# Gated attention and mixture-of-experts feed-forward with split fp16 weights

A Trainium2 kernel in raw Bass, and a series of changes to it. Each change is traced through the code, then its result is given.

The feed-forward stage normalises 4096 token rows, routes each to two of eight experts, and runs shared and routed work in items of 256 rows. The tensor engine multiplies, the scalar engine does tanh and the fp16 high halves, the vector engine does the gating, most low halves and the routing, gpsimd takes the low halves of the first three split units, builds some of the one-hots and gathers rows, and SP moves data. In the first feed-forward, each expert's fp32 weights are split between items into an fp16 high half and an fp16 low half of 64 times the weight. The raw words of experts 7 to 2 are staged in the slots of `g.wf` that experts two lower will fill, and experts 1 and 0 come through two piece buffers. Counting semaphores order it all: `split_hi` and `split_lo` rise once per split unit, and `slots_ok`, `lanes_ok`, `tiles_ok` and `inv_ok` order the routing tables.

## The inputs

The reference program's inputs, by name, type and shape:

~~~text
L0_attn_x: float32 [8, 512, 256]
L0_attn_norm_w: float32 [256]
L0_attn_W_v: float32 [256, 256]
L0_attn_W_a: float32 [4352, 256]
L0_attn_W_out: float32 [256, 256]
L0_ffn_router_w: float32 [8, 256]
L0_ffn_experts_bias: float32 [8]
L0_ffn_w1: float32 [8, 256, 512]
L0_ffn_w3: float32 [8, 256, 512]
L0_ffn_w2: float32 [8, 512, 256]
L0_ffn_sw1: float32 [1, 256, 512]
L0_ffn_sw3: float32 [1, 256, 512]
L0_ffn_sw2: float32 [1, 512, 256]
~~~

## The kernel

This version passes the check below. Parts that the changes do not touch are left out, as marked.

~~~python
from contextlib import ExitStack
import concourse.bass as bass
from concourse import mybir
F32 = mybir.dt.float32
F16 = mybir.dt.float16
I32 = mybir.dt.int32
U32 = mybir.dt.uint32
ALU = mybir.AluOpType
ACT = mybir.ActivationFunctionType
AX = mybir.AxisListType
P = 128
BATCH, TIME, D = 8, 512, 256
STEPS = P // BATCH
TILES = TIME // STEPS
KD = D // P
HID = 512
HC = HID // P
NE = 8
ITEM = 256
SHARED = BATCH * TIME // ITEM
SPARSE = 2 * BATCH * TIME // ITEM + NE - 1
HEADS, M = 16, 16
GATE = M * (M + 1)
ROW = GATE + M
WS = 64.0
AS = 4.0
EPS = 1e-5
WEXP = 2 * (2 * KD * HID + HC * D)
# ... lines 29 to 31 left out
KEPT = 2
GATHERS = 12
ROUND = 8
SLOT_TILES = SPARSE * ITEM // P
PAIRS = 2 * TILES
CHUNK = 16
PART = KD * HID
class Core:
    pass
def split_weights_high(act, g, base, raw, parts):
    for n, o_hi in enumerate(parts):
        last = act.activation(g.wf[:, base + o_hi:base + o_hi + PART], raw[:, n * PART:(n + 1) * PART], ACT.Copy, scale=WS)
    return last
def scale_weights(act, raw, parts):
    n = len(parts) * PART
    return act.activation(raw[:, 0:n], raw[:, 0:n], ACT.Copy, scale=WS)
def split_scaled(act, pool, g, base, raw, parts, high):
    for n, o_hi in enumerate(parts):
        w = base + o_hi
        if high:
            last = act.activation(g.wf[:, w:w + PART], raw[:, n * PART:(n + 1) * PART], ACT.Copy)
        else:
            last = pool.tensor_tensor(g.wf[:, w + PART:w + 2 * PART], raw[:, n * PART:(n + 1) * PART],
                                      g.wf[:, w:w + PART], ALU.subtract)
    return last
def split_weights_low(dve, g, base, raw, parts):
    for n, o_hi in enumerate(parts):
        w = base + o_hi
        last = dve.scalar_tensor_tensor(out=g.wf[:, w + PART:w + 2 * PART], in0=raw[:, n * PART:(n + 1) * PART],
                                        scalar=WS, in1=g.wf[:, w:w + PART], op0=ALU.mult, op1=ALU.subtract)
    return last
ALL_PARTS = (O1H, O3H, O2H)
def staged(g, e):
    place = NE - 1 if e == NE else e - 2
    return g.wf[:, place * WEXP:(place + 1) * WEXP].bitcast(F32)
def load_weight(eng, a, e, n, to, done):
    name = ("w1", "w3", "w2")[n]
    src = a["s" + name][0] if e == NE else a[name][e]
    eng.dma_start(to.rearrange("p (k n) -> p k n", n=D if n == 2 else HID),
                  src.rearrange("(k p) n -> p k n", p=P)).then_inc(done, 16)
def load_inputs(nc, g, a):
    with ExitStack() as ctx:
        sem = lambda n: ctx.enter_context(nc.semaphore(n))
# ... lines 75 to 89 left out
        def _(pool):
# ... lines 91 to 99 left out
            pool.memset(g.eps, EPS).then_inc(tri, 1)
            pool.iota(g.iota_i[:, 0:NE], pattern=[[1, NE]], base=0, channel_multiplier=0).then_inc(iotas, 1)
            pool.iota(g.iota_i[:, NE:NE + SHARED], pattern=[[ITEM, SHARED]], base=0, channel_multiplier=0).then_inc(iotas, 1)
            c = NE + SHARED + SPARSE
            pool.iota(g.iota_i[:, NE + SHARED:c], pattern=[[1, SPARSE]], base=0, channel_multiplier=0).then_inc(iotas, 1)
            pool.iota(g.iota_i[:, c:c + TILES], pattern=[[P, TILES]], base=-BATCH * TIME // 2,
                      channel_multiplier=1).then_inc(iotas, 1)
            pool.iota(g.iota_i[:, c + TILES:c + TILES + P], pattern=[[1, P]], base=0, channel_multiplier=0).then_inc(iotas, 1)
            pool.wait_ge(ident_z, 3)
            pool.affine_select(out=g.ident, in_=g.ident, compare_op=ALU.not_equal, fill=1.0, base=0,
# ... lines 110 to 114 left out
        def _(act):
            act.wait_ge(small_in, 16 * (KD + 2))
            act.activation(g.rw[:, 0], g.rw_raw, ACT.Copy, scale=WS).then_inc(consts, 1)
            act.wait_ge(shared_in, 48)
            split_weights_high(act, g, NE * WEXP, staged(g, NE), ALL_PARTS).then_inc(shared_hi, 1)
        @block.vector
        def _(dve):
# ... lines 122 to 134 left out
def tile_statistics(g, dve, t, stat):
    dve.bn_stats(g.stats[:, bass.ds(t * 6, 6)], g.x2[:, bass.ds(t * D, D)]).then_inc(stat, 1)
def mean_and_variance(g, dve, stat):
    dve.wait_ge(stat, TILES)
    for t in range(TILES):
        last = dve.bn_aggr(g.mv3[:, t], g.stats[:, t * 6:(t + 1) * 6])
    last.then_inc(stat, 1)
    dve.wait_ge(stat, TILES + 1)
def refined_rsqrt(dve, out, root, value, eps, tmp, then):
    then(dve.reciprocal(out, root))
    then(dve.tensor_tensor(tmp, out, out, ALU.mult))
    then(dve.scalar_tensor_tensor(out=tmp, in0=value, scalar=eps, in1=tmp, op0=ALU.add, op1=ALU.mult))
    then(dve.tensor_scalar(tmp, tmp, -0.5, 1.5, ALU.mult, ALU.add))
    then(dve.tensor_tensor(out, out, tmp, ALU.mult))
def ffn(nc, g, tag, a, out):
    first, final = a is not None, out is not None
    early = 12 if first else 8
    with ExitStack() as ctx:
        def sem(n):
            return ctx.enter_context(nc.semaphore(f"{tag}_{n}"))
# ... lines 155 to 162 left out
        def temp(n):
            for s in spare:
                if s[1] + n <= s[2]:
                    s[1] += n
                    return s[0][:, s[1] - n:s[1]]
            raise ValueError("no room")
# ... lines 169 to 176 left out
        ediff = temp(32)
        slot_f, slot_a, slot_b = (g.late[:, 9472 + n * PAIRS:9472 + (n + 1) * PAIRS] for n in range(3))
        lane_hot = [v.bitcast(F16).rearrange("p (c l) -> p c l", l=P) for v in (w[:, 0:1024], w[:, 3072:4096])]
        tile_hot = [g.late[:, 8192 + r * 640:8192 + r * 640 + CHUNK * SLOT_TILES // 2].bitcast(F16).rearrange(
# ... lines 181 to 188 left out
        def xn_part(n, l):
            return g.xn16[:, bass.ds(n * 4 * D, 4 * D)].rearrange("p (s l d) -> p s l d", s=2, l=2)[:, :, l]
        (stat, var_ok, std, r_rows, r_t, r_xt, r_hi, r_lo, r_mm, rt, diff_ok, e_ok, member_ok, rank_ok, slots_ok,
         lanes_ok, tiles_ok, inv_ok, tok_ok, xn_saved, t_done, xt_ok, up_done, tanh_ok, s_ok, hid_ok, h_hi, h_lo, dn_done, y_sh, y_sp,
         added) = map(sem, (
             "stat", "var_ok", "std", "r_rows", "r_t", "r_xt", "r_hi", "r_lo", "r_mm", "rt", "diff_ok", "e_ok",
             "member_ok", "rank_ok", "slots_ok", "lanes_ok", "tiles_ok", "inv_ok", "tok_ok", "xn_saved", "t_done", "xt_ok", "up_done",
             "tanh_ok", "s_ok", "hid_ok", "h_hi", "h_lo", "dn_done", "y_sh", "y_sp", "added"))
        if first:
            w_saved, scaled, split_hi, split_lo, new_stat = map(sem, ("w_saved", "scaled", "split_hi", "split_lo", "new_stat"))
            piece_in = [g.raw_in[NE - 1], g.raw_in[NE - 2]]
        else:
            w_back = sem("w_back")
        if final:
            stored = sem("stored")
        rows_sp = [sem("rows_sp0"), sem("rows_sp1")]
        y_out = [sem("y_out0"), sem("y_out1")]
        gat_in = g.gat_in
        def gathers_with(r):
            return len(range(r, PAIRS, GATHERS))
        piece = [w[:, 0:PART], g.late[:, 8192:8192 + PART]]
        n_whole, n_pieces = NE - KEPT, 3 * KEPT
        units = {item: [] for item in range(SHARED)}
        for n in range(n_whole):
            units[(0, 1, 2, 7, 7, 8)[n]].append(("expert", NE - 1 - n))
        for n in range(n_pieces):
            units[(8, 9, 9, 10, 10, 10)[n]].append(("piece", n))
        by_gpsimd = 3
        in_turn = [u for item in range(SHARED) for u in units[item]]
        def unit(u):
            kind, n = u
            if kind == "expert":
                return in_turn.index(u), n * WEXP, staged(g, n), ALL_PARTS
            return in_turn.index(u), (KEPT - 1 - n // 3) * WEXP, piece[n % 2], ALL_PARTS[n % 3:n % 3 + 1]
        slot_f_all = g.late[:, 9472:9472 + SLOT_TILES]
        def tile_one_hot(eng, c, n):
            j = c * CHUNK + n
            t = j % TILES
            return eng.tensor_scalar(tile_hot[c % 2][:, n], g.lanes[:, 0:SLOT_TILES], slot_a[:, j:j + 1],
                                     g.token[:, t:t + 1], ALU.is_equal, ALU.mult)
        block = ctx.enter_context(nc.Block())
        @block.tensor
        def _(pe):
            def transposes(src, bank, done):
                for l in range(2):
                    for k in range(KD):
                        for s in range(2):
                            last = pe.transpose(bank[:, l, k, s * P:(s + 1) * P], src((s * 2 + l) * D + k * P), g.ident16)
                last.then_inc(done, 1)
            def token_rows(n):
                return lambda c: g.xn16[:, bass.ds(n * 4 * D + c, P)]
            def router_rows(n, par):
                pe.wait_ge(r_lo, n + 1)
                if not (isinstance(n, int) and n < 2):
                    pe.wait_ge(r_xt, n - 1)
                transposes(token_rows(n), tbank[par], r_t)
# ... lines 245 to 256 left out
            router_rows(1, 1)
            with pe.Fori(0, SHARED // 2 - 1) as q:
                router(2 * q, 0)
                router_rows(2 * q + 2, 0)
# ... lines 261 to 264 left out
            def ranks():
                pe.wait_ge(member_ok, 1)
                pe.matmul(rp[:, 0:256], g.before, member, start=True, stop=True)
                pe.matmul(rp[:, 256:512], g.ones, member, start=True, stop=True).then_inc(rank_ok, 1)
            def tokens_of_slots(c):
                pe.wait_ge(lanes_ok, c + 1)
# ... lines 271 to 276 left out
            def shared_rows(gi, n):
                if not (isinstance(gi, int) and gi == 0):
                    pe.wait_ge(xt_ok, gi)
                transposes(token_rows(n), tbank[0], t_done)
            def sparse_rows(gi, half, par):
                pe.wait_ge(rows_sp[par], 32 * (half - early // 2) + 32)
                pe.wait_ge(xt_ok, gi)
                transposes(lambda c: rows[par].bitcast(F16)[:, c:c + P], tbank[0], t_done)
# ... lines 285 to 315 left out
            def item(gi, par, wu, wd, rows_next, y_free):
                up(gi, par, 0, wu)
                rows_next()
                if wd is not None:
                    y_free()
                    down(gi - 1, 1 - par, 0, wd)
                up(gi, par, 1, wu)
                if wd is not None:
                    down(gi - 1, 1 - par, 1, wd)
# ... lines 325 to 344 left out
            def load_expert(n, par):
                pe.reg_load(reg[par], g.texp[0:1, bass.ds(n, 1)])
            def expert(par):
                return pe.snap(reg[par], min_val=0, max_val=NE - 1) * WEXP
            pe.wait_ge(slots_ok, 1)
            if first:
                pe.wait_ge(split_lo, len(in_turn))
            else:
                pe.wait_ge(w_back, 16)
# ... lines 354 to 358 left out
                def ahead():
                    sparse_rows(gi + 1, (gi + 1) // 2, 1 - par)
                    load_expert(n + 1, 1 - par)
                item(gi, par, cur, before, ahead, lambda: pe.wait_ge(y_sh, gi - 2))
                before = cur
            with pe.Fori(0, (SPARSE - 5) // 2) as q:
# ... lines 365 to 367 left out
                def ahead_of_even():
                    sparse_rows(gi + 1, q + early // 2 + 2, 0)
                    load_expert(n + 1, 0)
                def ahead_of_odd():
                    sparse_rows(gi + 2, q + early // 2 + 2, 1)
                    load_expert(n + 2, 1)
                item(gi, 1, cur, before, ahead_of_even, lambda: pe.wait_ge(y_sp, n - 2))
                item(gi + 1, 0, expert(0), cur, ahead_of_odd, lambda: pe.wait_ge(y_sp, n - 1))
            n, gi = SPARSE - 2, early + SPARSE - 2
            before, cur = expert(0), expert(1)
            def ahead_of_last():
                sparse_rows(gi + 1, (gi + 1) // 2, 0)
                load_expert(n + 1, 0)
            item(gi, 1, cur, before, ahead_of_last, lambda: pe.wait_ge(y_sp, n - 2))
            last_e = expert(0)
            g0 = gi + 2
            item(gi + 1, 0, last_e, cur, lambda: shared_rows(g0, early), lambda: pe.wait_ge(y_sp, n - 1))
# ... lines 385 to 396 left out
        def _(act):
            act.wait_ge(var_ok, 1)
            act.activation(g.std, g.mv3[:, :, 1], ACT.Sqrt, bias=g.eps, scale=1.0).then_inc(std, 1)
            def router(n, par):
                act.wait_ge(r_t, n + 1)
                if not (isinstance(n, int) and n < 2):
                    act.wait_ge(r_mm, n - 1)
                act.activation(xt[par].rearrange("p l k t -> p (l k t)"), tbank[par].rearrange("p l k t -> p (l k t)"),
                               ACT.Copy).then_inc(r_xt, 1)
            def row_high(n, par):
                act.wait_ge(r_rows, n + 1)
                act.activation(xn_part(n, 0), hid[par].rearrange("p (s d) -> p s d", s=2), ACT.Copy).then_inc(r_hi, 1)
            row_high(0, 0)
            row_high(1, 1)
            router(0, 0)
            row_high(2, 0)
            router(1, 1)
            row_high(3, 1)
            with act.Fori(1, SHARED // 2 - 1) as q:
                router(2 * q, 0)
                row_high(2 * q + 2, 0)
                router(2 * q + 1, 1)
                row_high(2 * q + 3, 1)
            router(SHARED - 2, 0)
            router(SHARED - 1, 1)
            def split(u):
                n, base, raw, parts = unit(u)
                if u[0] == "expert":
                    act.wait_ge(g.raw_in[u[1]], 48)
                    if u[1] + 2 < NE:
                        act.wait_ge(split_lo, in_turn.index(("expert", u[1] + 2)) + 1)
                else:
                    act.wait_ge(piece_in[u[1] % 2], 48 + 16 * (u[1] // 2 + 1))
                    if u[1] % 3 == 0:
                        act.wait_ge(split_lo, in_turn.index(("expert", KEPT - 1 - u[1] // 3 + 2)) + 1)
                if n < by_gpsimd:
                    scale_weights(act, raw, parts).then_inc(scaled, 1)
                    act.wait_ge(scaled, n + 1)
                    split_scaled(act, None, g, base, raw, parts, True).then_inc(split_hi, 1)
                else:
                    split_weights_high(act, g, base, raw, parts).then_inc(split_hi, 1)
            def x_high(gi, par, last_up):
                act.wait_ge(t_done, gi + 1)
                if last_up is not None:
                    act.wait_ge(up_done, last_up)
                act.activation(xt[par].rearrange("p l k t -> p (l k t)"), tbank[0].rearrange("p l k t -> p (l k t)"),
                               ACT.Copy).then_inc(xt_ok, 1)
            def half(gi, par, h):
                m = 2 * gi + h
                act.wait_ge(up_done, m + 1)
                if not (isinstance(gi, int) and gi == 0):
                    act.wait_ge(h_lo, m - 1)
                act.activation(hid[h], gp[:, h], ACT.Tanh, scale=0.5 / WS).then_inc(tanh_ok, 1)
            def hid_high(gi, par, h):
                m = 2 * gi + h
                act.wait_ge(hid_ok, m + 1)
                if not (isinstance(gi, int) and gi < 2):
                    act.wait_ge(dn_done, m - 3)
                act.activation(hb[2 * par + h][:, 0].rearrange("p c t -> p (c t)"), hid[h], ACT.Copy).then_inc(h_hi, 1)
            def item(gi, par, nxt, y_copy):
                half(gi, par, 0)
                if nxt:
                    x_high(gi + 1, 1 - par, None if isinstance(gi, int) and gi == 0 else 2 * gi)
                hid_high(gi, par, 0)
                half(gi, par, 1)
                hid_high(gi, par, 1)
                y_copy()
            def y_stage(gi, par, n, first):
                act.wait_ge(dn_done, 2 * gi + 2)
                if not first:
                    act.wait_ge(y_out[par], first_free(n))
                act.activation(yst[par], yp[:, par], ACT.Copy).then_inc(y_sp, 1)
            def first_free(nh):
                return 16 * nh
            nothing = lambda: None
            x_high(0, 0, None)
            for n in range(2):
                item(n, n, True, nothing)
                for u in units[n] if first else []:
                    split(u)
            act.wait_ge(diff_ok, 1)
            act.activation(ediff, ediff, ACT.Exp).then_inc(e_ok, 1)
            if first:
                for n in range(2, early):
                    item(n, n % 2, True, nothing)
                    for u in units[n]:
                        split(u)
            else:
                with act.Fori(1, early // 2) as q:
                    item(2 * q, 0, True, nothing)
                    item(2 * q + 1, 1, True, nothing)
            gi = early
            item(gi, 0, True, nothing)
            item(gi + 1, 1, True, lambda: y_stage(gi, 0, 0, True))
            item(gi + 2, 0, True, lambda: y_stage(gi + 1, 1, 0, True))
            with act.Fori(0, (SPARSE - 3) // 2) as q:
                b = early + 2 * q + 3
# ... lines 494 to 500 left out
        def _(dve):
# ... lines 502 to 508 left out
            def then(ins):
                ins.then_inc(rt, 1)
                chain[0] += 1
                dve.wait_ge(rt, chain[0])
            dve.wait_ge(std, 1)
            refined_rsqrt(dve, g.rstd, g.std, g.mv3[:, :, 1], EPS, g.ms, then)
            def normalise(n, par):
                for s in range(2):
                    t = 2 * n + s
                    last = dve.tensor_scalar(hid[par][:, s * D:(s + 1) * D], g.x2[:, bass.ds(t * D, D)],
                                             g.mv[:, bass.ds(2 * t, 1)], g.rstd[:, bass.ds(t, 1)], ALU.subtract, ALU.mult)
                last.then_inc(r_rows, 1)
            def row_low(n, par):
                dve.wait_ge(r_hi, n + 1)
                dve.tensor_tensor(xn_part(n, 1), hid[par].rearrange("p (s d) -> p s d", s=2), xn_part(n, 0),
                                  ALU.subtract).then_inc(r_lo, 1)
            normalise(0, 0)
            normalise(1, 1)
# ... lines 527 to 533 left out
            def best_logits():
                dve.wait_ge(r_mm, SHARED)
                then(dve.scalar_tensor_tensor(out=logit3, in0=router_ps.rearrange("p (t e) -> p t e", e=NE), scalar=1.0 / WS,
                                              in1=g.bias.unsqueeze(1).broadcast_to((P, TILES, NE)), op0=ALU.mult, op1=ALU.add))
                for t in range(TILES):
                    last = dve.max(best3[:, t], logit3[:, t])
                then(last)
            def best_experts():
                for t in range(TILES):
                    last = dve.max_index(besti3[:, t], best3[:, t], logit3[:, t])
                then(last)
                dve.tensor_tensor(ediff, best3[:, :, 1], best3[:, :, 0], ALU.subtract).then_inc(diff_ok, 1)
            def members():
                then(dve.tensor_copy(chosen3, besti3[:, :, 0:2].rearrange("p t k -> p k t")))
                iota_e = g.iota[:, 0:NE].unsqueeze(1).broadcast_to((P, TILES, NE))
                for k, oh in ((0, oh0), (1, oh1)):
                    then(dve.tensor_tensor(oh.rearrange("p (t e) -> p t e", e=NE), iota_e,
                                           chosen3[:, k].unsqueeze(2).broadcast_to((P, TILES, NE)), ALU.is_equal))
                dve.tensor_tensor(member, oh0, oh1, ALU.add).then_inc(member_ok, 1)
            def shares():
                dve.wait_ge(e_ok, 1)
                then(dve.tensor_scalar(slot_f[:, 0:TILES], ediff, 1.0, None, ALU.add))
                then(dve.reciprocal(slot_f[:, 32:32 + TILES], slot_f[:, 0:TILES]))
                then(dve.tensor_scalar(g.cw[:, 0:TILES], slot_f[:, 32:32 + TILES], 0.5 / (WS * AS), None, ALU.mult))
                then(dve.tensor_tensor(g.cw[:, TILES:2 * TILES], g.cw[:, 0:TILES], ediff, ALU.mult))
            def counts():
# ... lines 560 to 562 left out
                for e in range(NE):
                    last = dve.tensor_tensor_scan(cum3[:, e], tot3[:, e], prod[:, 0:TILES], 0.0, ALU.add, ALU.add)
                then(last)
                then(dve.tensor_copy(count, cum3[:, :, TILES - 1]))
                fills3 = fills.rearrange("p (e j) -> p e j", e=NE)
                then(dve.tensor_tensor(fills3, count.unsqueeze(2).broadcast_to((P, NE, SHARED)),
                                       g.iota[:, NE:NE + SHARED].unsqueeze(1).broadcast_to((P, NE, SHARED)), ALU.is_gt))
                then(dve.tensor_reduce(ntile, fills3, AX.X, ALU.add))
                then(dve.tensor_tensor_scan(tend, ntile, prod[:, 0:NE], 0.0, ALU.add, ALU.add))
                then(dve.tensor_tensor(count, tend, ntile, ALU.subtract))
            def slots():
                slot3 = slot_of.rearrange("p (t e) -> p t e", e=NE)
                then(dve.tensor_tensor(slot3, cum3.rearrange("p e t -> p t e"), rp[:, 256:512].rearrange("p (t e) -> p t e", e=NE), ALU.subtract))
                then(dve.tensor_tensor(slot3, slot3, rp[:, 0:256].rearrange("p (t e) -> p t e", e=NE), ALU.add))
                then(dve.scalar_tensor_tensor(out=slot3, in0=count.unsqueeze(1).broadcast_to((P, TILES, NE)), scalar=float(ITEM),
                                              in1=slot3, op0=ALU.mult, op1=ALU.add))
                for k, oh in ((0, oh0), (1, oh1)):
                    then(dve.tensor_tensor(prod, oh, slot_of, ALU.mult))
                    then(dve.tensor_reduce(slot_f[:, k * TILES:(k + 1) * TILES], prod.rearrange("p (t e) -> p t e", e=NE), AX.X, ALU.add))
                then(dve.tensor_copy(g.slot, slot_f))
            def tiles():
                passed3 = passed.rearrange("p (n e) -> p n e", e=NE)
                then(dve.tensor_tensor(passed3, g.iota[:, NE + SHARED:].unsqueeze(2).broadcast_to((P, SPARSE, NE)),
                                       tend.unsqueeze(1).broadcast_to((P, SPARSE, NE)), ALU.is_ge))
                then(dve.tensor_reduce(prod[:, 0:SPARSE], passed3, AX.X, ALU.add))
                then(dve.tensor_scalar(g.texp, prod[:, 0:SPARSE], NE - 1.0, None, ALU.min))
            def split(u):
                n, base, raw, parts = unit(u)
                dve.wait_ge(split_hi, n + 1)
                split_weights_low(dve, g, base, raw, parts).then_inc(split_lo, 1)
            def places():
                then(dve.tensor_scalar(slot_a, slot_f, 1.0 / P, 0.5 - 0.5 / P, ALU.mult, ALU.subtract))
                then(dve.tensor_scalar(slot_a, slot_a, 12582912.0, None, ALU.add))
                then(dve.tensor_scalar(slot_a, slot_a, 12582912.0, None, ALU.subtract))
                then(dve.scalar_tensor_tensor(out=slot_b, in0=slot_a, scalar=-float(P), in1=slot_f, op0=ALU.mult, op1=ALU.add))
                dve.engine_nop().then_inc(slots_ok, 1)
            def one_hots(c):
                if c >= 2:
                    dve.wait_ge(inv_ok, c - 1)
                for n in range(CHUNK):
                    j = c * CHUNK + n
                    last = dve.tensor_scalar(lane_hot[c % 2][:, n], g.lanes, slot_b[:, j:j + 1], None, ALU.is_equal)
                    if n % 2 == 0:
                        last = tile_one_hot(dve, c, n)
                last.then_inc(lanes_ok, 1)
            def decode():
                dve.wait_ge(inv_ok, PAIRS // CHUNK)
                then(dve.tensor_scalar(slot_f_all, rp[:, 0:SLOT_TILES], BATCH * TIME / 2.0, None, ALU.add))
                then(dve.tensor_copy(g.tok, slot_f_all))
                dve.engine_nop().then_inc(tok_ok, 1)
            def half(gi, par, h):
                m = 2 * gi + h
                dve.wait_ge(tanh_ok, m + 1)
                dve.scalar_tensor_tensor(out=hid[h], in0=hid[h], scalar=1.0, in1=gp[:, h], op0=ALU.add, op1=ALU.mult).then_inc(s_ok, 1)
                dve.wait_ge(s_ok, m + 1)
                dve.scalar_tensor_tensor(out=hid[h], in0=hid[h], scalar=AS / (2 * WS * WS), in1=up_[:, h],
                                         op0=ALU.mult, op1=ALU.mult).then_inc(hid_ok, 1)
            def hid_low(gi, par, h):
                m = 2 * gi + h
                dve.wait_ge(h_hi, m + 1)
                dve.tensor_tensor(hb[2 * par + h][:, 1].rearrange("p c t -> p (c t)"), hid[h],
                                  hb[2 * par + h][:, 0].rearrange("p c t -> p (c t)"), ALU.subtract).then_inc(h_lo, 1)
            def add_y(gi, n, par):
                dve.wait_ge(dn_done, 2 * gi + 2)
                xs = g.x2[:, bass.ds(n * 2 * D, 2 * D)]
                dve.scalar_tensor_tensor(out=xs, in0=yp[:, par], scalar=0.5 / (WS * AS), in1=xs,
                                         op0=ALU.mult, op1=ALU.add).then_inc(y_sh, 1)
            def item(gi, par, add, extra=(None, None)):
                half(gi, par, 0)
                hid_low(gi, par, 0)
                if extra[0]:
                    extra[0]()
                half(gi, par, 1)
                hid_low(gi, par, 1)
                if add is not None:
                    add_y(gi - 1, add, 1 - par)
                if extra[1]:
                    extra[1]()
            item(0, 0, None, (best_logits, best_experts))
            item(1, 1, 0, (members, None))
            item(2, 0, 1, (shares, counts))
            item(3, 1, 2, (slots, tiles))
            places()
            item(4, 0, 3, (lambda: one_hots(0), lambda: one_hots(1)))
            item(5, 1, 4, (None, lambda: one_hots(2)))
            item(6, 0, 5, (lambda: one_hots(3), decode))
            item(7, 1, 6)
            if first:
                dve.wait_ge(split_lo, by_gpsimd)
                for u in units[7]:
                    split(u)
                for n in range(8, early):
                    item(n, n % 2, n - 1)
                    for u in units[n]:
                        split(u)
            item(early, 0, early - 1)
            with dve.Fori(0, (SPARSE - 1) // 2) as q:
                b = early + 2 * q + 1
                item(b, 1, None)
                item(b + 1, 0, None)
            def combine(t):
                for k in range(2):
                    n = 2 * t + k
                    r = n % GATHERS
                    earlier = n // GATHERS + (0 if first else gathers_with(r))
                    dve.wait_ge(gat_in[r], 16 * earlier + 16)
                    xs = g.x2[:, t * D:(t + 1) * D]
                    if k == 1:
                        dve.wait_ge(added, n)
                    dve.scalar_tensor_tensor(out=xs, in0=gat[r], scalar=g.cw[:, t + k * TILES:t + k * TILES + 1], in1=xs,
                                             op0=ALU.mult, op1=ALU.add).then_inc(added, 1)
                if first:
                    dve.wait_ge(added, 2 * t + 2)
                    tile_statistics(g, dve, t, new_stat)
            b, per_item = early + SPARSE, 3 if first else 4
            item(b, 1, None)
            for m in range(1, SHARED - early):
                item(b + m, 1 - m % 2, early + m - 1)
                for t in range(per_item * (m - 1), per_item * m):
                    combine(t)
            add_y(b + SHARED - early - 1, SHARED - 1, 0)
            for t in range(per_item * (SHARED - early - 1), TILES):
                combine(t)
            if first:
                mean_and_variance(g, dve, new_stat)
        @block.gpsimd
        def _(pool):
            def split(u):
                n, base, raw, parts = unit(u)
                pool.wait_ge(split_hi, n + 1)
                split_scaled(None, pool, g, base, raw, parts, False).then_inc(split_lo, 1)
            if first:
                for u in in_turn[:by_gpsimd]:
                    split(u)
            pool.wait_ge(slots_ok, 1)
            for c in range(PAIRS // CHUNK):
                if c >= 2:
                    pool.wait_ge(inv_ok, c - 1)
                for n in range(1, CHUNK, 2):
                    last = tile_one_hot(pool, c, n)
                last.then_inc(tiles_ok, 1)
            if first:
                pool.wait_ge(split_lo, len(in_turn))
            pool.wait_ge(tok_ok, 1)
            pool.wait_ge(xn_saved, 16)
            for n in range(SPARSE):
                if n >= 2:
                    pool.wait_ge(t_done, early + n - 1)
                for s in range(2):
                    c = 2 * n + s
                    pool.indirect_dma_start(rows[n % 2][:, s * D:(s + 1) * D], None, g.xn_dram,
                                            bass.IndirectOffsetOnAxis(ap=g.tok[:, c:c + 1], axis=0)).then_inc(rows_sp[n % 2], 16)
            pool.wait_ge(y_out[0], 16 * (SPARSE // 2 + 1))
            pool.wait_ge(y_out[1], 16 * (SPARSE // 2))
            for t in range(TILES):
                for k in range(2):
                    n = 2 * t + k
                    r = n % GATHERS
                    if n >= GATHERS:
                        pool.wait_ge(added, n - GATHERS + 1)
                    pool.indirect_dma_start(gat[r], None, g.outs,
                                            bass.IndirectOffsetOnAxis(ap=g.slot[:, k * TILES + t:k * TILES + t + 1], axis=0)
                                            ).then_inc(gat_in[r], 16)
        @block.sync
        def _(sp):
            sp.wait_ge(r_lo, SHARED)
            sp.dma_start(g.xn_dram.rearrange("(t p) d -> p t d", p=P),
                         g.xn.rearrange("p (t d) -> p t d", d=D)).then_inc(xn_saved, 16)
            if first:
                sp.wait_ge(inv_ok, PAIRS // CHUNK)
                for n in range(n_pieces):
                    if n >= 2:
                        sp.wait_ge(split_lo, in_turn.index(("piece", n - 2)) + 1)
                    load_weight(sp, a, KEPT - 1 - n // 3, n % 3, piece[n % 2], piece_in[n % 2])
                sp.wait_ge(split_lo, len(in_turn))
            else:
                sp.dma_start(g.wf[:, KEPT * WEXP:NE * WEXP], g.w_dram).then_inc(w_back, 16)
            def store(n, par):
                start = sp.snap(n * ITEM)
                sp.wait_ge(y_sp, n + 1)
                sp.dma_start(g.outs[bass.ds(start, ITEM)].rearrange("(s p) d -> p s d", p=P),
                             yst[par].rearrange("p (s d) -> p s d", s=2)).then_inc(y_out[par], 16)
            loops = (SPARSE - 3) // 2
            with sp.Fori(0, loops) as q:
                store(2 * q, 0)
                store(2 * q + 1, 1)
                if first:
                    bit = (NE - KEPT) * WEXP // loops
                    sp.dma_start(g.w_dram[:, bass.ds(q * bit, bit)],
# ... lines 752 to 754 left out
            store(SPARSE - 1, 0)
            if first:
                sp.wait_ge(w_saved, 16 * loops)
            if final:
# ... lines 759 to 767 left out
ORDER = [("maximum", 0), ("maximum", 1), ("low_next", 0), ("maximum", 2), ("maximum", 3), ("finish", 0),
# ... lines 769 to 771 left out
FILLERS = {2 * n + 1: work for n, work in enumerate(ORDER)}
def attention(nc, g, a):
    with ExitStack() as ctx:
        def sem(n):
            return ctx.enter_context(nc.semaphore(f"att_{n}"))
        w = g.work
        at = [0]
        def take(n):
            at[0] += n
            assert at[0] <= g.work_words
            return w[:, at[0] - n:at[0]]
# ... lines 783 to 823 left out
        LAG_R, LAG_S, LAG_O = 1, 3, 4
# ... lines 825 to 832 left out
        def on(it, lag):
            return not isinstance(it, int) or 0 <= it - lag < TILES
        def ahead(it):
            return not isinstance(it, int) or it + 1 < TILES
# ... lines 837 to 955 left out
            def h_high(k, par):
                act.wait_ge(ht_ps, k + 1)
                if not (isinstance(k, int) and k < 2):
                    act.wait_ge(l_ps, 8 * k - 8)
                act.activation(ht[par][:, 0].rearrange("p k t -> p (k t)"), tph, ACT.Copy).then_inc(ht_hi, 1)
            def h_row(k, par):
                if not (isinstance(k, int) and k < 2):
                    act.wait_ge(ht_ps, k - 1)
                act.activation(hrow[par], g.x2[:, bass.ds(k * D, D)], ACT.Identity, bias=g.hb[:, bass.ds(k, 1)],
                               scale=g.hs[:, bass.ds(k, 1)]).then_inc(h_ok, 1)
            def x_self(k):
                act.wait_ge(h_ok, k + 1)
                xs = g.x2[:, bass.ds(k * D, D)]
                act.activation(xs, xs, ACT.Identity, bias=g.xb[:, bass.ds(k, 1)], scale=g.xa[:, bass.ds(k, 1)]).then_inc(x_ok, 1)
# ... lines 970 to 975 left out
                def exponential(k, kpar, j):
                    act.wait_ge(sub_ok, k * 4 + j + 1)
                    e = gate[kpar][:, 4 * j:4 * j + 4, 0:GATE]
                    act.activation(e, e, ACT.Exp).then_inc(ex_ok, 1)
                def logits(j):
                    if not (isinstance(it, int) and it < 2) and j % 2 == 0:
                        act.wait_ge(g_out[par][j // 2], 16 * q)
                    act.wait_ge(l_ps, it * 8 + j + 1)
                    act.activation(gate[par][:, 2 * j:2 * j + 2, 0:GATE], lp[j % 3][:, :, 0:GATE],
                                   ACT.Copy, scale=1.0 / WS).then_inc(l_ev, 1)
# ... lines 986 to 1019 left out
        def _(pool):
            def body(it, q, par):
                if on(it, LAG_R):
                    k = it - LAG_R
                    gv = gate[1 - par][:, :, 0:GATE].rearrange("p h (i j) -> p h i j", j=M + 1)
                    for j in range(4):
# ... lines 1026 to 1028 left out
                        t4 = tree.rearrange("p (h i) c -> p h i c", h=4)
                        pool.tensor_tensor(t4, e[:, :, :, 1:9], e[:, :, :, 9:17], ALU.add).then_inc(tr, 1)
                        for n, wd in enumerate((4, 2, 1)):
                            pool.wait_ge(tr, c + n + 1)
                            pool.tensor_tensor(tree[:, :, 0:wd], tree[:, :, 0:wd], tree[:, :, wd:2 * wd], ALU.add).then_inc(tr, 1)
                        pool.wait_ge(tr, c + 4)
                        if j == 0 and not (isinstance(it, int) and k == 0):
                            pool.wait_ge(zr_ok, 8 * k)
                        pool.tensor_tensor(zsum[:, 64 * j:64 * j + 64].rearrange("p (h i) -> p h i", h=4),
                                           t4[:, :, :, 0], e[:, :, :, 0], ALU.add).then_inc(z_ok, 1)
                        pool.wait_ge(z_ok, k * 4 + j + 1)
                if on(it, 0):
                    gv = gate[par][:, :, 0:GATE].rearrange("p h (i j) -> p h i j", j=M + 1)
                    for j in range(4):
                        pool.wait_ge(mx_ok, it * 16 + 4 * j + 4)
                        e = gv[:, 4 * j:4 * j + 4]
                        m = mx[par][:, 64 * j:64 * j + 64].rearrange("p (h i) -> p h i", h=4)
                        pool.tensor_tensor(e, e, m.unsqueeze(3).broadcast_to((P, 4, M, M + 1)), ALU.subtract).then_inc(sub_ok, 1)
            iterations(pool, body)
        @block.vector
        def _(dve):
# ... lines 1050 to 1061 left out
            def then(ins):
                ins.then_inc(rc, 1)
                chain[0] += 1
                dve.wait_ge(rc, chain[0])
# ... lines 1066 to 1077 left out
            def h_low(k, par):
                dve.wait_ge(ht_hi, k + 1)
                dve.tensor_tensor(ht[par][:, 1].rearrange("p k t -> p (k t)"), tph,
                                  ht[par][:, 0].rearrange("p k t -> p (k t)"), ALU.subtract).then_inc(ht_lo, 1)
            dve.engine_nop().then_inc(scales_ok, 1)
            h_low(0, 0)
            def body(it, q, par):
                def low_next():
                    h_low(it + 1, 1 - par)
# ... lines 1087 to 1094 left out
                def invert(j):
                    k = it - LAG_R
                    dve.wait_ge(z_ok, 4 * k + j + 1)
                    dve.reciprocal(gate[1 - par][:, 4 * j:4 * j + 4, GATE:ROW],
                                   zsum[:, 64 * j:64 * j + 64].rearrange("p (h i) -> p h i", h=4)).then_inc(zr_ok, 1)
# ... lines 1100 to 1106 left out
                def finish(j):
                    invert(j)
                    times_v(j)
                def out_low():
                    k = it - LAG_O
                    dve.wait_ge(ot_hi, k + 1)
                    dve.tensor_tensor(ot[:, 1].rearrange("p k t -> p (k t)"), tpo, ot[:, 0].rearrange("p k t -> p (k t)"),
                                      ALU.subtract).then_inc(ot_lo, 1)
                def add_out():
                    k = it - LAG_O
                    dve.wait_ge(o_ok, k + 1)
                    dve.wait_ge(x_ok, k + 1)
                    xs = g.x2[:, bass.ds(k * D, D)]
                    dve.scalar_tensor_tensor(out=xs, in0=o_ps, scalar=1.0 / WS, in1=xs, op0=ALU.mult, op1=ALU.add).then_inc(x_add, 1)
                def other_work(place):
                    what, n = FILLERS.get(place, (None, 0))
# ... lines 1123 to 1134 left out
                def new_statistics(t):
                    if t <= it - LAG_O - 1:
                        dve.wait_ge(x_add, t + 1)
                        tile_statistics(g, dve, t, stat)
# ... lines 1139 to 1146 left out
                for t in range(STEPS):
# ... lines 1148 to 1156 left out
                    if scan:
                        dve.wait_ge(sc, c + 1)
                        dve.tensor_reduce(dots, rows, AX.X, ALU.add).then_inc(sc, 1)
                    other_work(3 * t + 1)
                    if scan:
# ... lines 1162 to 1169 left out
def build(nc, a, out):
    g = Core()
    with ExitStack() as ctx:
        def sb(name, shape, dt):
            return ctx.enter_context(nc.sbuf_tensor(name, shape, dt))[:]
# ... lines 1175 to 1206 left out
        g.psum = ctx.enter_context(nc.psum_tensor("psum", [P, 8, 512], F32))[:]
        rows = SPARSE * ITEM
        g.xn_dram = nc.dram_tensor("token_rows", (BATCH * TIME, D), F32, kind="Internal").ap()
        g.outs = nc.dram_tensor("slot_outputs", (rows, D), F32, kind="Internal").ap()
        g.w_dram = nc.dram_tensor("split_weights", (P, (NE - KEPT) * WEXP), F16, kind="Internal").ap()
        gd = [nc.dram_tensor(f"gates{r}", (P, HEADS * ROW), F32, kind="Internal").ap() for r in range(2)]
        g.g_dram = gd
        g.y_dram = nc.dram_tensor("head_outputs", (P, STEPS * M), F32, kind="Internal").ap()
        g.raw_in = {e: ctx.enter_context(nc.semaphore(f"raw_in{e}")) for e in range(KEPT, NE)}
        g.gat_in = [ctx.enter_context(nc.semaphore(f"gat_in{r}")) for r in range(GATHERS)]
# ... lines 1217 to 1220 left out
_INS = {"L0_attn_x": "x", "L0_attn_norm_w": "norm_w", "L0_attn_W_v": "W_v", "L0_attn_W_a": "W_a",
# ... lines 1222 to 1224 left out
def kernel(**inputs):
# ... lines 1226 to 1230 left out
    for name, short in _INS.items():
        arr = np.ascontiguousarray(inputs[name])
        arrays[f"in_{short}"] = arr
        aps[short] = nc.dram_tensor(f"in_{short}", arr.shape, mybir.dt.from_np(arr.dtype), kind="ExternalInput").ap()
    out = nc.dram_tensor("out", (BATCH, TIME, D), F32, kind="ExternalOutput").ap()
# ... lines 1236 to 1239 left out
~~~

## The check

Each version is built for the chip and then run in the instruction-level simulator with its race detector on. The run must end, and the outputs must be finite and agree with the reference within bounds. A version can fail by a data race (a PSUM bank conflict among them), a semaphore race, a deadlock, NaN or inf, wrong values, a read of memory that it has not written, or a refusal by the build. The simulator fills memory that was never written with NaN and refuses most reads of bytes that still belong to an earlier tile.

## Change 1, to the kernel above

~~~diff
--- before.py
+++ after.py
@@ -210,10 +210,9 @@
         n_whole, n_pieces = NE - KEPT, 3 * KEPT
         units = {item: [] for item in range(SHARED)}
         for n in range(n_whole):
-            units[(0, 1, 2, 7, 7, 8)[n]].append(("expert", NE - 1 - n))
+            units[(0,1,2,4,5,6)[n]].append(("expert", NE - 1 - n))
         for n in range(n_pieces):
-            units[(8, 9, 9, 10, 10, 10)[n]].append(("piece", n))
-        by_gpsimd = 3
+            units[7 + n // 2].append(("piece", n))
         in_turn = [u for item in range(SHARED) for u in units[item]]
         def unit(u):
             kind, n = u
@@ -429,12 +428,9 @@
                     act.wait_ge(piece_in[u[1] % 2], 48 + 16 * (u[1] // 2 + 1))
                     if u[1] % 3 == 0:
                         act.wait_ge(split_lo, in_turn.index(("expert", KEPT - 1 - u[1] // 3 + 2)) + 1)
-                if n < by_gpsimd:
-                    scale_weights(act, raw, parts).then_inc(scaled, 1)
-                    act.wait_ge(scaled, n + 1)
-                    split_scaled(act, None, g, base, raw, parts, True).then_inc(split_hi, 1)
-                else:
-                    split_weights_high(act, g, base, raw, parts).then_inc(split_hi, 1)
+                scale_weights(act, raw, parts).then_inc(scaled, 1)
+                act.wait_ge(scaled, n + 1)
+                split_scaled(act, None, g, base, raw, parts, True).then_inc(split_hi, 1)
             def x_high(gi, par, last_up):
                 act.wait_ge(t_done, gi + 1)
                 if last_up is not None:
@@ -586,10 +582,6 @@
                                        tend.unsqueeze(1).broadcast_to((P, SPARSE, NE)), ALU.is_ge))
                 then(dve.tensor_reduce(prod[:, 0:SPARSE], passed3, AX.X, ALU.add))
                 then(dve.tensor_scalar(g.texp, prod[:, 0:SPARSE], NE - 1.0, None, ALU.min))
-            def split(u):
-                n, base, raw, parts = unit(u)
-                dve.wait_ge(split_hi, n + 1)
-                split_weights_low(dve, g, base, raw, parts).then_inc(split_lo, 1)
             def places():
                 then(dve.tensor_scalar(slot_a, slot_f, 1.0 / P, 0.5 - 0.5 / P, ALU.mult, ALU.subtract))
                 then(dve.tensor_scalar(slot_a, slot_a, 12582912.0, None, ALU.add))
@@ -647,14 +639,10 @@
             item(5, 1, 4, (None, lambda: one_hots(2)))
             item(6, 0, 5, (lambda: one_hots(3), decode))
             item(7, 1, 6)
-            if first:
-                dve.wait_ge(split_lo, by_gpsimd)
-                for u in units[7]:
-                    split(u)
-                for n in range(8, early):
-                    item(n, n % 2, n - 1)
-                    for u in units[n]:
-                        split(u)
+            if early > 8:
+                with dve.Fori(4, early // 2) as q:
+                    item(2 * q, 0, 2 * q - 1)
+                    item(2 * q + 1, 1, 2 * q)
             item(early, 0, early - 1)
             with dve.Fori(0, (SPARSE - 1) // 2) as q:
                 b = early + 2 * q + 1
@@ -691,8 +679,9 @@
                 n, base, raw, parts = unit(u)
                 pool.wait_ge(split_hi, n + 1)
                 split_scaled(None, pool, g, base, raw, parts, False).then_inc(split_lo, 1)
+            before_slots = 3
             if first:
-                for u in in_turn[:by_gpsimd]:
+                for u in in_turn[:before_slots]:
                     split(u)
             pool.wait_ge(slots_ok, 1)
             for c in range(PAIRS // CHUNK):
@@ -702,6 +691,8 @@
                     last = tile_one_hot(pool, c, n)
                 last.then_inc(tiles_ok, 1)
             if first:
+                for u in in_turn[before_slots:]:
+                    split(u)
                 pool.wait_ge(split_lo, len(in_turn))
             pool.wait_ge(tok_ok, 1)
             pool.wait_ge(xn_saved, 16)
~~~

The change has the scalar engine scale every unit in place, moves all low-half splits from the vector engine to gpsimd, three before slots_ok and the rest after the one-hots, and reschedules the units. Two things are to be checked: whether every split_lo wait in ACT's split can be met without gpsimd needing later ACT work, and whether raw holds WS-scaled words whenever split_scaled subtracts g.wf from it.

ACT splits experts 5, 4, 3 and 2 after items 2, 4, 5 and 6, on `split_lo` 1, 2, 3 and 4. gpsimd posts counts 1 to 3 ahead of `slots_ok`, from `split_hi` 1 to 3 of items 0 to 2. Count 4 comes behind its one-hots, whose last chunk waits for `inv_ok` 2. ACT's item 6 ends on `hid_ok` 14, which the vector engine posts behind `one_hots(3)` and the same `inv_ok` 2. Pieces 0 and 3 wait for 5 and 6, experts split after items 5 and 6, while the pieces follow items 7 to 9. Every count rests on ACT work already issued.

`scale_weights` rewrites `raw` with `scale=WS`. `scaled` rises once per unit and ACT waits for `n + 1` before copying to `g.wf`. gpsimd waits for `split_hi` `n + 1`, so it subtracts the fp16 rounding of 64w from 64w. SP reloads a piece buffer behind the `split_lo` of piece n - 2, and an expert overwrites staged words behind the `split_lo` of the expert two higher, so `raw` stays scaled until it is read.

Verdict: it passes the check.

Result: the version passed the check.

## Change 2, to the kernel above

~~~diff
--- before.py
+++ after.py
@@ -429,12 +429,9 @@
                     act.wait_ge(piece_in[u[1] % 2], 48 + 16 * (u[1] // 2 + 1))
                     if u[1] % 3 == 0:
                         act.wait_ge(split_lo, in_turn.index(("expert", KEPT - 1 - u[1] // 3 + 2)) + 1)
-                if n < by_gpsimd:
-                    scale_weights(act, raw, parts).then_inc(scaled, 1)
-                    act.wait_ge(scaled, n + 1)
-                    split_scaled(act, None, g, base, raw, parts, True).then_inc(split_hi, 1)
-                else:
-                    split_weights_high(act, g, base, raw, parts).then_inc(split_hi, 1)
+                scale_weights(act, raw, parts).then_inc(scaled, 1)
+                act.wait_ge(scaled, n + 1)
+                split_scaled(act, None, g, base, raw, parts, True).then_inc(split_hi, 1)
             def x_high(gi, par, last_up):
                 act.wait_ge(t_done, gi + 1)
                 if last_up is not None:
~~~

The change makes the scalar engine scale raw in place and then copy the high half for every unit, while gpsimd and the vector engine keep their shares of the low halves. Two things are to be checked: whether each low half equals WS times the loaded weight minus its high half on both split_scaled and split_weights_low, and whether scaled reaches n + 1 at each ACT wait.

ACT now rewrites `raw` as 64w for all twelve units. gpsimd takes units 0 to 2 through `split_scaled`, which subtracts `g.wf` from `raw` and leaves the rounding residue. The vector engine takes units 3 to 11 through `split_weights_low`, whose `scalar=WS` with `op0=ALU.mult` multiplies the scaled `raw` by 64 again. Its low half is 4096w - 64w = 4032w, so the pair stands for 4096w where 64w is meant.

These units are experts 4 to 0, so their gate and up sums are 64 times too large. For a positive gate z and an up value u, the factors `0.5 / WS` and `AS / (2 * WS * WS)` then yield 16384zu in place of 4 silu(z)u. `hid_high` narrows that to fp16, which ends at 65504, so each zu above 4 becomes inf. `hid_low` reads that inf.

`scaled` rises once per unit in the order of `in_turn`, so each ACT wait for `n + 1` is met.

Verdict: it produces NaN or inf.

Result: the version produced NaN or inf.

~~~text
NonfiniteError: work has 2032 nonfinite elements, 3.1005859375%
~~~

## Change 3, on top of change 1

~~~diff
--- before.py
+++ after.py
@@ -210,7 +210,7 @@
         n_whole, n_pieces = NE - KEPT, 3 * KEPT
         units = {item: [] for item in range(SHARED)}
         for n in range(n_whole):
-            units[(0,1,2,4,5,6)[n]].append(("expert", NE - 1 - n))
+            units[(0, 0, 1, 1, 2, 3)[n]].append(("expert", NE - 1 - n))
         for n in range(n_pieces):
             units[7 + n // 2].append(("piece", n))
         in_turn = [u for item in range(SHARED) for u in units[item]]
@@ -428,9 +428,7 @@
                     act.wait_ge(piece_in[u[1] % 2], 48 + 16 * (u[1] // 2 + 1))
                     if u[1] % 3 == 0:
                         act.wait_ge(split_lo, in_turn.index(("expert", KEPT - 1 - u[1] // 3 + 2)) + 1)
-                scale_weights(act, raw, parts).then_inc(scaled, 1)
-                act.wait_ge(scaled, n + 1)
-                split_scaled(act, None, g, base, raw, parts, True).then_inc(split_hi, 1)
+                split_weights_high(act, g, base, raw, parts).then_inc(split_hi, 1)
             def x_high(gi, par, last_up):
                 act.wait_ge(t_done, gi + 1)
                 if last_up is not None:
@@ -679,7 +677,7 @@
                 n, base, raw, parts = unit(u)
                 pool.wait_ge(split_hi, n + 1)
                 split_scaled(None, pool, g, base, raw, parts, False).then_inc(split_lo, 1)
-            before_slots = 3
+            before_slots = n_whole
             if first:
                 for u in in_turn[:before_slots]:
                     split(u)
~~~

The change moves the whole-expert splits to items 0 to 3, lets gpsimd do all six before slots_ok, and has ACT write high halves through split_weights_high instead of scale_weights and split_scaled. Two things are to be checked: whether gpsimd can finish six units before slots_ok without a cycle of waits, and whether raw and g.wf carry the same scale when split_scaled subtracts them.

The six experts are split after items 0, 0, 1, 1, 2 and 3. ACT's waits there, for `split_lo` 1 to 4, concern units whose `split_hi` it posted an item or more earlier. gpsimd needs `split_hi` up to 6, complete after item 3, before it waits for `slots_ok`. The first `lanes_ok`, on which `tokens_of_slots` waits, is posted in vector item 4, so the one-hots are first asked for after item 3's work. No circle closes.

`split_weights_high` reads `raw` and writes `g.wf` with `scale=WS`: the high half is 64w and `raw` stays w. gpsimd's `split_scaled` applies no factor, so the low half is w - 64w = -63w. High plus low stand for w.

All twelve units go this way, so every matrix of the eight routed experts is 64 times too small, while `0.5 / WS` and `AS / (2 * WS * WS)` divide as if it were 64w. The hidden value shrinks from 4 silu(z)u to about zu / 2048, and the down weights lose another factor of 64. The routed contribution is finite and nearly absent.

Verdict: it gives wrong values.

Result: the version gave wrong values.

~~~text
output 0 (8, 512, 256): relative error 9.863e-01 (under 2e-2 is asked for); farthest at (0, 16, 245): 13.381949424743652 for -7.850003242492676
~~~
